# A change to a kernel

A Trainium2 kernel in Tile. Each change is traced through the code before it is run; then its result is given, and at the end why.

## The inputs

From the reference program:

~~~python
kernel_name = 'mk_adj_resnorm_d4_adj_256_372c4f'
~~~

The reference program's inputs, by name, type and shape:

~~~text
x: float32 [4096, 256]
adj: int32 [4096, 4096]
L0_gnn_positions: float32 [4096, 3]
L0_gnn_curv_feats: float32 [4096, 6]
L0_gnn_W: float32 [256, 256]
L0_gnn_a_l: float32 [8, 32]
L0_gnn_a_r: float32 [8, 32]
L0_gnn_Wc: float32 [8, 6]
L0_gnn_gate: float32 []
L1_gnn_W_fc: float32 [256, 256]
L1_gnn_b_fc: float32 [256]
L1_gnn_w_att: float32 [512]
L1_gnn_b_att: float32 []
L2_gnn_W: float32 [4, 256, 64]
L2_gnn_a1: float32 [4, 64]
L2_gnn_a2: float32 [4, 64]
L2_gnn_Wr: float32 [256, 256]
L2_gnn_br: float32 [256]
L2_gnn_gamma: float32 [256]
L2_gnn_beta: float32 [256]
L3_gnn_W0: float32 [256, 256]
L3_gnn_W1: float32 [256, 256]
L3_gnn_a1: float32 [512, 1]
L3_gnn_W2: float32 [256, 256]
L3_gnn_a2: float32 [512, 1]
L3_gnn_W3: float32 [256, 256]
L3_gnn_a3: float32 [512, 1]
~~~

## The kernel

This version passes the check below. Parts that the changes do not touch are left out, as marked.

~~~python
from contextlib import ExitStack
import concourse.bass as bass
import concourse.tile as tile
from concourse import mybir
from concourse._compat import with_exitstack
from concourse.masks import make_identity
F32 = mybir.dt.float32
F32R = mybir.dt.float32r
BF16 = mybir.dt.bfloat16
U8 = mybir.dt.uint8
I32 = mybir.dt.int32
AF = mybir.ActivationFunctionType
ALU = mybir.AluOpType
AX = mybir.AxisListType
PSUM = bass.MemoryType.PSUM
DRAM = bass.MemoryType.DRAM
P = 128
IC = 512
C = 256
EPS = 1e-5
NOT_EDGE = -1e30
SLOT_TILES = [29, 21, 18, 17, 15, 15, 14, 13, 13, 12, 12, 11, 11, 11, 10, 10,
              10, 10, 10, 9, 9, 9, 9, 9, 9, 9, 8, 8, 8, 8, 8, 8]
@with_exitstack
def gnn_stack(ctx: ExitStack, tc: tile.TileContext, a: dict, out: bass.AP):
    nc = tc.nc
    N = out.shape[0]
    NT = N // P
    NIC = N // IC
    ITS = IC // P
    ctx.enter_context(nc.allow_non_contiguous_dma(reason="small parameters and replicated rows"))
    const = ctx.enter_context(tc.tile_pool(name="const", bufs=1))
    carry = ctx.enter_context(tc.tile_pool(name="carry", bufs=2))
    epi = ctx.enter_context(tc.tile_pool(name="epi", bufs=2))
    dram = ctx.enter_context(tc.tile_pool(name="dram", bufs=1, space=DRAM))
    ident = const.tile([P, P], F32, name="ident")
    make_identity(nc, ident)
    ones = const.tile([P, P], F32, name="ones")
    nc.vector.memset(ones, 1.0)
    eps = const.tile([P, 1], F32, name="eps")
    nc.vector.memset(eps, EPS)
    mask_d = dram.tile([NIC, P, NT, IC], U8, name="mask_d")
    def tags(pool, names):
        count = [0]
        def ps(shape, name):
            count[0] += 1
            return pool.tile(shape, F32, name=name, tag=names[count[0] % len(names)])
        return ps
    class Projection:
        def __init__(self, name, nh, scores, nf, w, wt, V=None, f1=None, bias=None, pre=None, extra=None):
            self.name, self.nh, self.nf, self.V, self.f1, self.bias, self.extra = name, nh, nf, V, f1, bias, extra
            self.w, self.wt, self.scores, self.pre = w, wt, scores, pre
            self.f2 = carry.tile([P, NT, nh], F32, name=f"{name}_f2", tag="f2")
            self.xs = carry.tile([P, 2, NT], F32, name=f"{name}_xs", tag="xs")
            self.cs = carry.tile([P, nh, C // nh + 1], F32, name=f"{name}_cs", tag="cs")
        def prepare(self, st, ps):
            self.ps = ps
            nh, nf = self.nh, self.nf
            wp = st.enter_context(tc.tile_pool(name=f"{self.name}_w", bufs=1))
            self.xp = st.enter_context(tc.tile_pool(name=f"{self.name}_x", bufs=2))
            wx = wp.tile([P, 2, C + nf], F32, name="wx")
            nc.gpsimd.dma_start(wx[:, :, 0:C], self.w.rearrange("(k p) o -> p k o", p=P))
            wt = wp.tile([P, 2, C], F32, name="wt")
            nc.gpsimd.dma_start(wt, self.wt.rearrange("(k p) o -> p k o", p=P))
            amat = wp.tile([P, 2, nf], F32, name="amat")
# ... lines 66 to 73 left out
            if self.pre is not None:
                pre = wp.tile([P, 2, C], F32, name="pre")
                nc.gpsimd.dma_start(pre, self.pre.rearrange("(k p) o -> p k o", p=P))
                both = wp.tile([P, 2, C + nf], F32, name="both")
# ... lines 78 to 84 left out
            if self.bias is not None:
                self.bx = wp.tile([P, C + nh], F32, name="bx")
                nc.gpsimd.dma_start(self.bx[:, 0:C], self.bias.partition_broadcast(P))
                bcol = wp.tile([P, 2, 1], F32, name="bcol")
                nc.gpsimd.dma_start(bcol, self.bias.rearrange("(k p o) -> p k o", p=P, o=1))
                wide = wp.tile([P, 2, P], F32, name="bwide")
# ... lines 91 to 95 left out
            if self.extra is not None:
                self.wr = wp.tile([P, 2, C], F32, name="wr")
                nc.gpsimd.dma_start(self.wr, self.extra[0].rearrange("(k p) o -> p k o", p=P))
        def rows(self, T, x):
            nh, ps = self.nh, self.ps
            pt = ps([P, 2, P], "xT_p")
            xT = self.xp.tile([P, 2, P], F32, name="xT")
# ... lines 103 to 126 left out
        def sums(self):
            nh = self.nh
            total = self.xp.tile([P, 2, 1], F32, name="total")
            nc.vector.tensor_reduce(total, self.xs, AX.X, ALU.add)
            wide = self.xp.tile([P, 2, P], F32, name="total_w", bufs=1)
            nc.vector.tensor_copy(wide, total.to_broadcast([P, 2, P]))
            pc = self.ps([P, C], "pc")
            for kt in range(2):
                nc.tensor.matmul(pc, wide[:, kt, :], self.wx[:, kt, 0:C], start=kt == 0, stop=kt == 1)
            nc.vector.memset(self.cs, float(N))
            pc_h, D = pc.rearrange("p (h d) -> p h d", h=nh), C // nh
            if self.bias is None:
                nc.vector.tensor_copy(self.cs[:, :, 0:D], pc_h)
            else:
                nc.vector.scalar_tensor_tensor(self.cs[:, :, 0:D], self.bx[:, 0:C].rearrange("p (h d) -> p h d", h=nh),
                                               float(N), pc_h, ALU.mult, ALU.add)
    def extremes(pool, ps, f2, nh, more=None):
        hl = pool.tile([P, 2 if more is None else 3, nh], F32, name="hl")
# ... lines 145 to 151 left out
        pt = ps([k, P], "spread_p")
        nc.tensor.transpose(pt, hl.rearrange("p a h -> p (a h)"), ident)
        best = pool.tile([k, 1], F32, name="spread_b")
        nc.vector.tensor_reduce(best, pt, AX.X, ALU.max)
        wide = pool.tile([k, P], F32, name="spread_w")
# ... lines 157 to 159 left out
        res = pool.tile([P, hl.shape[1], nh], F32, name="spread_r")
        nc.vector.tensor_copy(res.rearrange("p a h -> p (a h)"), pb)
        return hl, res
    def shifts(pool, high, neg_low, s, name):
        shape = list(high.shape)
        neg_M = pool.tile(shape, F32, name=f"{name}_neg_M")
        nc.vector.tensor_scalar_mul(neg_M, high, -1.0)
        v_shift = pool.tile(shape, F32, name=f"{name}_v_shift")
        nc.vector.tensor_scalar_mul(v_shift, high, -0.75)
        nc.vector.scalar_tensor_tensor(v_shift, neg_low, 0.25, v_shift, ALU.mult, ALU.add)
        sc = pool.tile(shape, F32, name=f"{name}_sc")
        nc.vector.tensor_sub(sc, high, neg_low)
        nc.vector.tensor_scalar_mul(sc, sc, 0.5 * s)
        return neg_M, v_shift, sc
    def row_factors(pool, ps, hl, fT, s, r_d, width, name):
        nh = fT.shape[0]
        ends = pool.tile([nh, 2], F32, name="ends")
        for k in range(2):
            pt = ps([nh, P], "ends_p")
            nc.tensor.transpose(pt, hl[:, k, :], ident)
            nc.vector.tensor_reduce(ends[:, k:k + 1], pt, AX.X, ALU.max)
        neg_M, _, sc = shifts(pool, ends[:, 0:1], ends[:, 1:2], s, name)
        for i in range(0, N, width):
            f = fT[:, i:i + width]
            nc.vector.tensor_scalar(f, f, neg_M, ends[:, 1:2], ALU.max, ALU.min)
            nc.scalar.activation(f, f, AF.Exp, bias=sc, scale=s)
            nc.sync.dma_start(r_d[:, i:i + width], f)
    def moments(y, mv):
        st = epi.tile([P, nc.vector.BN_STATS_DIM], F32, name="bn_st")
        nc.vector.bn_stats(st, y)
        nc.vector.bn_aggr(mv, st)
    def inv_std(mv, rs):
        nc.scalar.activation(rs, mv[:, :, 1], AF.Sqrt, bias=eps)
        nc.vector.reciprocal(rs, rs)
    def normed(dst, y, mv, rs):
        nc.vector.tensor_scalar(dst, y, mv[:, 0:1], rs, ALU.subtract, ALU.mult)
    def elu(o):
        neg = epi.tile([P, C], F32, name="elu_neg")
        nc.vector.tensor_scalar_min(neg, o, 0.0)
        nc.scalar.activation(neg, neg, AF.Exp)
        nc.vector.tensor_scalar_max(o, o, 0.0)
        nc.vector.scalar_tensor_tensor(o, neg, -1.0, o, ALU.add, ALU.add)
    def quotients(num, den, cs, nh, it):
        d = C // nh
        emp = epi.tile([P, 1], F32, name="emp")
        nc.vector.tensor_scalar(emp, den[:, 0, :], 0.0, None, ALU.is_equal)
        fixed = epi.tile([P, nh, d + 1], F32, name="fixed")
        nc.vector.scalar_tensor_tensor(fixed[:, :, 0:d], cs[:, :, 0:d], emp, num, ALU.mult, ALU.add)
        nc.vector.scalar_tensor_tensor(fixed[:, :, d:], cs[:, :, d:], emp, den, ALU.mult, ALU.add)
        rden = epi.tile([P, nh, 1], F32, name="rden")
        nc.vector.reciprocal(rden, fixed[:, :, d:])
        y = epi.tile([P, C], F32, name=f"y{it}", bufs=1)
        nc.vector.tensor_tensor(y.rearrange("p (h d) -> p h d", h=nh), fixed[:, :, 0:d],
                                rden.to_broadcast([P, nh, d]), ALU.mult)
        return y
    def residual_norm(ys, res, dst, i0):
        mv = epi.tile([P, len(ys), 2], F32, name="mv")
        for it, y in enumerate(ys):
            xr = epi.tile([P, C], F32, name="xr")
            nc.sync.dma_start(xr, res[i0 + it * P:i0 + (it + 1) * P, :])
            nc.gpsimd.tensor_add(y, y, xr)
            moments(y, mv[:, it, :])
        rs = epi.tile([P, len(ys)], F32, name="rs")
        inv_std(mv, rs)
        for it, y in enumerate(ys):
            normed(y, y, mv[:, it, :], rs[:, it:it + 1])
            nc.sync.dma_start(dst[i0 + it * P:i0 + (it + 1) * P, :], y)
    def f1_rows(proj, f_d):
        def sink(T, pf):
            f = proj.xp.tile([proj.nh, P], F32, name="f1")
            nc.vector.tensor_copy(f, pf)
            nc.sync.dma_start(f_d[:, T * P:(T + 1) * P], f)
        return sink
    def project_rows(proj, ys, i0):
        for it, y in enumerate(ys):
            proj.rows(i0 // P + it, y)
    H0, D0, CF = 8, 32, 6
    L = 16
    G = P // L
    KF = CF * L
    KD = KF + 1
    VW = H0 * (D0 + 1)
    TW = VW + H0 + KF
    NC = N // P
    BL = 4
    JR = 4
    ON_ACT = 3
    s1 = dram.tile([N, C], F32, name="s1")
    def layer0():
        lin = 1.0 - 0.2
        with ExitStack() as st:
            lp = st.enter_context(tc.tile_pool(name="l0", bufs=1))
            r_d = dram.tile([H0, N], F32, name="r0_d")
            table = dram.tile([N + 1, TW], F32, name="table0")
            cells = a["adjT"].rearrange("j (c i) -> (j c) i", i=P)
            ci = lp.tile([KD, 3, N // L], F32, name="ci")
            nc.vector.memset(ci[KF:KD], 0.0)
            cw = lp.tile([P, NT, H0], F32, name="cw")
            kw = lp.tile([KD, H0, L], F32, name="kw")
            with tc.tile_pool(name="l0_c", bufs=1) as cp, tc.tile_pool(name="l0_cps", bufs=1, space=PSUM) as cps:
                craw = cp.tile([P, N // L // P, KF], F32, name="craw")
                nc.sync.dma_start(craw, a["curv"].rearrange("(a g l) f -> g a (l f)", g=P, l=L))
                cj = cp.tile([CF, N], F32, name="cj")
                nc.sync.dma_start(cj, a["curvT"])
                for k in range(N // L // P):
                    pt = cps.tile([KF, P], F32, name="ci_p")
                    nc.tensor.transpose(pt, craw[:, k, :], ident)
                    nc.vector.tensor_copy(ci[0:KF, 0, k * P:(k + 1) * P], pt)
                nc.vector.tensor_scalar_mul(ci[0:KF, 1, :], ci[0:KF, 0, :], 0.5)
                nc.vector.tensor_scalar_mul(ci[0:KF, 2, :], ci[0:KF, 0, :], -1.0)
                wc = cp.tile([CF, H0], F32, name="wc")
                nc.gpsimd.dma_start(wc, a["L0_WcT"])
                gate = cp.tile([CF, 1], F32, name="gate")
                nc.gpsimd.dma_start(gate, a["L0_gate"][0].partition_broadcast(CF))
                nc.vector.tensor_scalar_mul(wc, wc, gate)
                rep = cp.tile([CF, L, CF], F32, name="rep")
                nc.vector.tensor_copy(rep, ident[0:CF, 0:CF].unsqueeze(1).to_broadcast([CF, L, CF]))
                pj = cps.tile([P, NT, H0], F32, name="cw_p")
                for T in range(NT):
                    nc.tensor.matmul(pj[:, T, :], cj[:, T * P:(T + 1) * P], wc, start=True, stop=True)
                nc.vector.tensor_copy(cw, pj)
                rng = cp.tile([CF, 2], F32, name="rng")
                nc.vector.tensor_reduce(rng[:, 0:1], cj, AX.X, ALU.max)
                nc.vector.tensor_reduce(rng[:, 1:2], cj, AX.X, ALU.min)
                nc.vector.tensor_scalar_mul(rng[:, 1:2], rng[:, 1:2], 0.5)
                nc.vector.tensor_sub(rng[:, 0:1], rng[:, 0:1], rng[:, 1:2])
                pw = cps.tile([KF, H0], F32, name="wc_p")
                nc.tensor.matmul(pw, rep.rearrange("p l f -> p (l f)"), wc, start=True, stop=True)
                wcol = cp.tile([KF, H0], F32, name="wcol")
                nc.vector.tensor_scalar_mul(wcol, pw, 2.0)
                delta = cp.tile([KF, L], F32, name="delta")
                nc.vector.tensor_reduce(delta, ident[0:KF, 0:KF].rearrange("p (l f) -> p l f", f=CF), AX.X, ALU.add)
                nc.vector.tensor_tensor(kw[0:KF], delta.unsqueeze(1).to_broadcast([KF, H0, L]),
                                        wcol.unsqueeze(2).to_broadcast([KF, H0, L]), ALU.mult)
                part = cp.tile([CF, 2, H0, 1], F32, name="wc_part")
                nc.vector.tensor_scalar(part[:, 0, :, 0], wc, 2.0, 0.0, ALU.mult, ALU.max)
                nc.vector.tensor_scalar(part[:, 1, :, 0], wc, 2.0, 0.0, ALU.mult, ALU.min)
                wide = cp.tile([CF, 2, H0, L], F32, name="wc_wide")
                nc.vector.tensor_copy(wide, part.to_broadcast([CF, 2, H0, L]))
                pc = cps.tile([1, H0 * L], F32, name="pc")
                for k in range(2):
                    nc.tensor.matmul(pc, rng[:, k:k + 1], wide[:, k].rearrange("p h l -> p (h l)"), start=k == 0, stop=k == 1)
                neg_pc = cp.tile([1, H0 * L], F32, name="neg_pc")
                nc.vector.tensor_scalar_mul(neg_pc, pc, -1.0)
                nc.sync.dma_start(kw[KF:KD].rearrange("p h l -> p (h l)"), neg_pc)
            kw_flat = kw.rearrange("p h l -> p (h l)")
            far = lp.tile([P, P], BF16, name="far")
            nc.vector.tensor_scalar_mul(far, ident, NOT_EDGE)
            ones_b = lp.tile([P, P], BF16, name="ones_b")
            nc.vector.memset(ones_b, 1.0)
            zeros = lp.tile([P, IC], BF16, name="zeros")
            nc.vector.memset(zeros, 0.0)
            upto = lp.tile([P, P], BF16, name="upto")
            nc.gpsimd.affine_select(upto, ones_b, pattern=[[1, P]], compare_op=ALU.is_ge, fill=0.0, base=0,
                                    channel_multiplier=-1)
            count_i = lp.tile([P, P], I32, name="count_i")
            nc.gpsimd.iota(count_i, pattern=[[1, P]], base=0, channel_multiplier=0)
            count = lp.tile([P, P], BF16, name="count")
            nc.vector.tensor_copy(count, count_i)
            tiles = lp.tile([P, NT], BF16, name="tiles")
            nc.vector.tensor_scalar_add(tiles, count[:, 0:NT], -float(NT))
            row_i = lp.tile([P, 1], I32, name="row_i")
            nc.gpsimd.iota(row_i, pattern=[[0, 1]], base=0, channel_multiplier=1)
            row = lp.tile([P, 1], F32, name="row")
            nc.vector.tensor_copy(row, row_i)
            go_on = lp.tile([P, BL, NT], F32, name="go_on")
            nc.vector.memset(go_on, 1.0)
            nc.vector.memset(go_on[:, :, 0:1], 0.0)
            sizes = lp.tile([P, NC], F32, name="sizes")
            adj_pool = st.enter_context(tc.tile_pool(name="l0_adj", bufs=2))
            lists = st.enter_context(tc.tile_pool(name="l0_list", bufs=2))
            pool = st.enter_context(tc.tile_pool(name="l0_ps", bufs=1, space=PSUM))
            ps = tags(pool, ["pa", "pb"])
            def edges(c):
                ai = adj_pool.tile([P, N], I32, name="ai")
                nc.sync.dma_start(ai, a["adj"][c * P:(c + 1) * P, :])
                ab = adj_pool.tile([P, N], BF16, name="ab")
                for k in range(2):
                    half = slice(k * N // 2, (k + 1) * N // 2)
                    nc.scalar.activation(ab[:, half], ai[:, half], AF.Relu)
                return ab
            def flags(f, k, ab):
                pf = ps([P, NT], "flags")
                for T in range(NT):
                    nc.tensor.matmul(pf[:, T:T + 1], ab[:, T * P:(T + 1) * P], ones_b[:, 0:1], start=True, stop=True)
                nc.vector.tensor_scalar(f[:, k, :], pf, 0.0, None, ALU.is_gt)
            def places(c0, f):
                flat = f.rearrange("p b t -> p (b t)")
                upto_p = ps([P, BL * NT], "upto_p")
                nc.tensor.matmul(upto_p, upto, flat, start=True, stop=True)
                total_p = ps([P, BL * NT], "total_p")
                nc.tensor.matmul(total_p, ones_b, flat, start=True, stop=True)
                x = lists.tile([P, BL * NT], F32, name="place")
                nc.vector.tensor_tensor_scan(x, go_on.rearrange("p b t -> p (b t)"), total_p, 0.0, ALU.mult, ALU.add)
                nc.vector.tensor_copy(sizes[:, c0:c0 + BL], x.rearrange("p (b t) -> p b t", b=BL)[:, :, NT - 1])
                nc.vector.tensor_sub(x, x, total_p)
                nc.vector.tensor_add(x, x, upto_p)
                nc.vector.tensor_mul(x, x, flat)
                xi = lists.tile([P, 3, BL * NT], I32, name="place_i")
                nc.vector.tensor_scalar_add(xi[:, 0], x, -1.0)
                nc.vector.tensor_single_scalar(xi[:, 1], xi[:, 0], 7, op=ALU.arith_shift_right)
                nc.vector.tensor_single_scalar(xi[:, 2], xi[:, 0], P - 1, op=ALU.bitwise_and)
                at = lists.tile([P, 2, BL, NT], BF16, name="place_b", bufs=3)
                nc.vector.tensor_copy(at.rearrange("p k b t -> p k (b t)"), xi[:, 1:])
                return at
            def listed(c, at, b):
                A = SLOT_TILES[c]
                here = lists.tile([P, NT, P], BF16, name="here")
                nc.vector.tensor_tensor(here, count.unsqueeze(1).to_broadcast([P, NT, P]),
                                        at[:, 1, b, :].unsqueeze(2).to_broadcast([P, NT, P]), ALU.is_equal)
                rhs = lists.tile([P, NT, 2, A], BF16, name="rhs")
                nc.vector.tensor_tensor(rhs[:, :, 1, :], count[:, 0:A].unsqueeze(1).to_broadcast([P, NT, A]),
                                        at[:, 0, b, :].unsqueeze(2).to_broadcast([P, NT, A]), ALU.is_equal)
                nc.vector.tensor_tensor(rhs[:, :, 0, :], rhs[:, :, 1, :], tiles.unsqueeze(2).to_broadcast([P, NT, A]),
                                        ALU.mult)
                nc.vector.tensor_scalar_mul(rhs[:, :, 1, :], rhs[:, :, 1, :], row)
                pl = ps([P, 2, A], "list_p")
                for T in range(NT):
                    nc.tensor.matmul(pl, here[:, T, :], rhs[:, T], start=T == 0, stop=T == NT - 1)
                x = lists.tile([P, 2, A], F32, name="list")
                nc.vector.tensor_copy(x, pl)
                nc.vector.scalar_tensor_tensor(x[:, 0], x[:, 0], float(P), x[:, 1], ALU.mult, ALU.add)
                idx = lists.tile([P, 2, A], I32, name="idx", bufs=BL + 2)
                nc.vector.tensor_scalar_add(idx[:, 0], x[:, 0], float(N))
                nc.vector.tensor_scalar(x[:, 1], x[:, 0], float(N), float(N - 1), ALU.add, ALU.min)
                nc.vector.tensor_scalar(idx[:, 1], x[:, 1], float(NC), float(c), ALU.mult, ALU.add)
                return idx
            fs = {}
            ats = {}
            idxs = {}
            def list_step(c):
                if c + 2 * BL < NC:
                    k, b = divmod(c + 2 * BL, BL)
                    if b == 0:
                        fs[k] = lists.tile([P, BL, NT], BF16, name="f")
                    flags(fs[k], b, edges(c + 2 * BL))
                    if b == BL - 1:
                        ats[k] = places(k * BL, fs.pop(k))
                if 0 <= c + BL < NC:
                    k, b = divmod(c + BL, BL)
                    idxs[c + BL] = listed(c + BL, ats[k], b)
            for c in range(-2 * BL, -BL):
                list_step(c)
            with ExitStack() as pr:
                pp = pr.enter_context(tc.tile_pool(name="l0_pro", bufs=1))
                xp = pr.enter_context(tc.tile_pool(name="l0_px", bufs=4))
                pps = pr.enter_context(tc.tile_pool(name="l0_pps", bufs=5, space=PSUM))
                def ps_p(shape, name):
                    return pps.tile(shape, F32, name=name, tag="p")
                V = pp.tile([P, NT, TW], F32, name="V0")
                by_head = V[:, :, 0:VW].rearrange("p t (h d) -> p t h d", h=H0)
                nc.vector.memset(by_head[:, :, :, D0:], 1.0)
                curv = pp.tile([P, NT, 1, CF], F32, name="curv")
                nc.sync.dma_start(curv[:, :, 0, :], a["curv"].rearrange("(t p) f -> p t f", p=P))
                nc.vector.tensor_copy(V[:, :, VW + H0:].rearrange("p t (l f) -> p t l f", f=CF),
                                      curv.to_broadcast([P, NT, L, CF]))
                none = pp.tile([1, TW], F32, name="none")
                nc.vector.memset(none, 0.0)
                nc.sync.dma_start(table[N:N + 1, :], none)
                scores = []
                for h in range(H0):
                    kt, p0 = divmod(h * D0, P)
                    scores.append((kt, p0, D0, h, a["L0_a_r"][h:h + 1, :].rearrange("o d -> d o")))
                    scores.append((kt, p0, D0, H0 + h, a["L0_a_l"][h:h + 1, :].rearrange("o d -> d o")))
                fT = pp.tile([H0, N], F32, name="fT0")
                proj = Projection("p0", H0, scores, 2 * H0, a["L0_Wio"], a["L0_Woi"],
                                  V=lambda T: by_head[:, T, :, 0:D0], f1=lambda T, pf: nc.vector.tensor_copy(fT[:, T * P:(T + 1) * P], pf))
                proj.prepare(pr, ps_p)
                for T in range(NT):
                    xt = xp.tile([P, C], F32, name="xt")
                    nc.sync.dma_start(xt, a["x"][T * P:(T + 1) * P, :])
                    proj.rows(T, xt)
                proj.sums()
                f2, csb = proj.f2, proj.cs
                with tc.tile_pool(name="l0_st", bufs=1) as sp:
                    g = sp.tile([P, NT, H0], F32, name="g0")
# ... lines 436 to 440 left out
                    v = sp.tile([P, NT, H0], F32, name="v0")
                    for h in range(H0):
                        nc.scalar.activation(v[:, :, h], g[:, :, h], AF.Exp, bias=v_shift[:, h:h + 1])
                        nc.scalar.activation(V[:, :, VW + h], f2[:, :, h], AF.Exp, bias=sc[:, h:h + 1], scale=-lin)
                    for T in range(NT):
                        nc.vector.tensor_tensor(by_head[:, T], by_head[:, T],
                                                v[:, T, :].unsqueeze(2).to_broadcast([P, H0, D0 + 1]), ALU.mult)
                        nc.sync.dma_start(table[T * P:(T + 1) * P, :], V[:, T, :])
                    row_factors(sp, ps_p, hl, fT, lin, r_d, N, "l0r")
            for c in range(-BL, 0):
                list_step(c)
            two = st.enter_context(tc.tile_pool(name="l0_two", bufs=2))
            three = st.enter_context(tc.tile_pool(name="l0_three", bufs=3))
            got = st.enter_context(tc.tile_pool(name="l0_got", bufs=10))
            ps_acc = st.enter_context(tc.tile_pool(name="l0_acc", bufs=2, space=PSUM))
            ps_s = st.enter_context(tc.tile_pool(name="l0_s", bufs=2, space=PSUM))
            def mask_bytes(k):
                j, ic = divmod(k, NIC)
                ai = two.tile([P, IC], I32, name="at")
                nc.sync.dma_start(ai, a["adjT"][j * P:(j + 1) * P, ic * IC:(ic + 1) * IC])
                mb = two.tile([P, IC], U8, name="mb")
                nc.vector.tensor_scalar(mb, ai, 0.0, None, ALU.is_gt)
                nc.sync.dma_start(mask_d[ic, :, j, :], mb)
            class Block:
                def __init__(self, c, t0, n, idx):
                    self.c, self.t0, self.n = c, t0, n
                    self.rows, self.far = [], []
                    for k in range(t0, t0 + n):
                        g = got.tile([P, TW], F32, name="g")
                        m = got.tile([P, P], I32, name="m")
                        if idx is None:
                            nc.sync.dma_start(g, table[k * P:(k + 1) * P, :])
                            nc.sync.dma_start(m, a["adjT"][k * P:(k + 1) * P, c * P:(c + 1) * P])
                        else:
                            nc.gpsimd.indirect_dma_start(g[:, :], None, table[:, :],
                                                         bass.IndirectOffsetOnAxis(ap=idx[:, 0, k:k + 1], axis=0))
                            nc.gpsimd.indirect_dma_start(m[:, :], None, cells,
                                                         bass.IndirectOffsetOnAxis(ap=idx[:, 1, k:k + 1], axis=0))
                        self.rows.append(g)
                        self.far.append(m)
                def differences(self):
                    n = self.n * P
                    pt = ps([KF, JR * P], "cj_p")
                    for k, g in enumerate(self.rows):
                        nc.tensor.transpose(pt[:, k * P:(k + 1) * P], g[:, VW + H0:], ident)
                    cj = two.tile([KD, JR * P], F32, name="cj")
                    nc.vector.memset(cj[KF:KD, :], 1.0)
                    nc.scalar.copy(cj[0:KF, 0:n], pt[:, 0:n])
                    self.d = two.tile([KD, G, JR * P], F32, name="d")
                    for g in range(G):
                        k = self.c * G + g
                        if g < G - ON_ACT:
                            nc.vector.tensor_scalar(self.d[:, g, 0:n], cj[:, 0:n], ci[:, 0, k:k + 1], ci[:, 1, k:k + 1],
                                                    ALU.max, ALU.subtract)
                        else:
                            nc.scalar.activation(self.d[:, g, 0:n], cj[:, 0:n], AF.Relu, bias=ci[:, 2, k:k + 1])
                def pair_terms(self, k):
                    ne = three.tile([P, P], BF16, name="ne")
                    nc.scalar.activation(ne, self.far[k], AF.Relu, bias=1.0, scale=-1.0)
                    by_group = ne.rearrange("p (g l) -> p g l", l=L)
                    s = ps_s.tile([P, G, H0, L], F32, name="s")
                    for q in range(0, G, 4):
                        nc.tensor.matmul(s[:, q:q + 4], far,
                                         by_group[:, q:q + 4].unsqueeze(2).to_broadcast([P, 4, H0, L]),
                                         start=True, stop=False)
                        for g in range(q, q + 4):
                            nc.tensor.matmul(s[:, g], self.d[:, g, k * P:(k + 1) * P], kw_flat, start=False, stop=g == q + 3)
                    e = three.tile([P, H0, P], F32, name="e")
                    nc.scalar.activation(e.rearrange("p h (g l) -> p g h l", l=L), s, AF.Exp)
                    return e
            def chunk(c, n, idx, after):
                R = two.tile([P, H0, P], F32, name="R0")
                nc.sync.dma_start(R, r_d[:, c * P:(c + 1) * P].partition_broadcast(P))
                acc = ps_acc.tile([P, H0 // 2, P], F32, name="acc0")
                nc.tensor.matmul(acc, zeros[0:1, 0:P], zeros[0:1, :], start=True, stop=False)
                for t0 in range(0, n, JR):
                    blk = Block(c, t0, min(JR, n - t0), idx)
                    blk.differences()
                    for k in range(blk.n):
                        e = blk.pair_terms(k)
                        g = blk.rows[k]
                        for h in range(H0):
                            nc.vector.scalar_tensor_tensor(e[:, h, :], R[:, h, :], g[:, VW + h:VW + h + 1], e[:, h, :],
                                                           ALU.max, ALU.mult)
                        for h in range(H0):
                            o = 64 * (h % 2)
                            nc.tensor.matmul(acc[o:o + D0 + 1, h // 2, :], g[:, h * (D0 + 1):(h + 1) * (D0 + 1)], e[:, h, :],
                                             start=False, stop=t0 + k == n - 1 and h >= H0 - 2)
                        after()
                sb = two.tile([97, H0 // 2, P], F32, name="sb0")
                nc.any.tensor_copy(sb, acc[0:97])
                pt = ps([P, H0 // 2, P], "sums0")
                for q in range(H0 // 2):
                    nc.tensor.transpose(pt[:, q, 0:97], sb[:, q, :], ident[0:97, 0:97])
                sums = pt.rearrange("p q (b d) -> p (q b) d", b=2)
                return quotients(sums[:, :, 0:D0], sums[:, :, D0:D0 + 1], csb, H0, c % ITS)
            todo = iter(range(NT * NIC))
            def convert():
                k = next(todo, None)
                if k is not None:
                    mask_bytes(k)
            ys = []
            for c in range(NC):
                list_step(c)
                ys.append(chunk(c, SLOT_TILES[c], idxs.pop(c), convert))
                if len(ys) == ITS:
                    residual_norm(ys, a["x"], s1, (c + 1 - ITS) * P)
                    ys = []
            for k in todo:
                mask_bytes(k)
            room = lp.tile([P, NC], F32, name="room")
            for c in range(NC):
                nc.vector.memset(room[:, c:c + 1], float(SLOT_TILES[c] * P))
            nc.vector.tensor_sub(sizes, sizes, room)
            worst = lp.tile([P, 1], F32, name="worst")
            nc.vector.tensor_reduce(worst, sizes, AX.X, ALU.max)
            over = lp.tile([P, 1], I32, name="over")
            nc.vector.tensor_scalar(over, worst, 0.0, None, ALU.is_gt)
            with tc.If(nc.values_load(over[0:1, 0:1], min_val=0, max_val=1) > 0):
                ys = []
                for c in range(NC):
                    ys.append(chunk(c, NT, None, lambda: None))
                    if len(ys) == ITS:
                        residual_norm(ys, a["x"], s1, (c + 1 - ITS) * P)
                        ys = []
    layer0()
    TG = 4
    def masks(pool, ic, nk, T):
        m = pool.tile([P, nk, TG, IC], U8, name="mask")
        for k in range(nk):
            nc.sync.dma_start(m[:, k], mask_d[ic + k, :, T:T + TG, :])
        return m
    def wide_accumulators(pool):
        return [pool.tile([P, C + 2], F32, name="acc", bufs=6) for _ in range(ITS)]
    def wide_quotients(acc, cs):
        return [quotients(t[:, 0:C].unsqueeze(1), t[:, C:C + 1].unsqueeze(1), cs, 1, it) for it, t in enumerate(acc)]
    def vector_scores(pairs):
        return [(kt, 0, P, col, vec[kt * P:(kt + 1) * P, :]) for col, vec in pairs for kt in range(2)]
    s2 = dram.tile([N, C], F32, name="s2")
    s3 = dram.tile([N, C], F32, name="s3")
    V1_d = dram.tile([NT, P, C], F32, name="V1_d")
    with ExitStack() as st:
        xp = st.enter_context(tc.tile_pool(name="l1_px", bufs=4))
        pool = st.enter_context(tc.tile_pool(name="l1_pps", bufs=1, space=PSUM))
        stage = {}
        def staged(T):
            stage[T] = xp.tile([P, 1, C], F32, name="staged")
            return stage[T]
        p1 = Projection("p1", 1, vector_scores([(0, a["L1_w_att"][C:].rearrange("(c o) -> c o", o=1))]), 1,
                        a["L1_Wio"], a["L1_Woi"], V=staged, bias=a["L1_b_fc"])
        p1.prepare(st, tags(pool, [f"p{k}" for k in range(6)]))
        for T in range(NT):
            xt = xp.tile([P, C], F32, name="xt")
            nc.sync.dma_start(xt, s1[T * P:(T + 1) * P, :])
            p1.rows(T, xt)
            nc.gpsimd.dma_start(V1_d[T], stage.pop(T)[:, 0, :])
        p1.sums()
    va = ctx.enter_context(tc.tile_pool(name="va", bufs=1))
    H2, D2 = 4, C // 4
    def layer1(proj, nxt):
        with ExitStack() as st:
            lp = st.enter_context(tc.tile_pool(name="l1", bufs=1))
            two = st.enter_context(tc.tile_pool(name="l1_two", bufs=2))
            work = st.enter_context(tc.tile_pool(name="l1_work", bufs=4))
            pool = st.enter_context(tc.tile_pool(name="l1_ps", bufs=1, space=PSUM))
# ... lines 606 to 608 left out
            v = lp.tile([P, NT], F32, name="v")
            nc.scalar.activation(v, proj.f2[:, :, 0], AF.Exp, bias=v_shift)
            Vp = lp.tile([P, NT, 2, C + 2], F32R, name="Vp")
            for T in range(NT):
                V = work.tile([P, C + 2], F32, name="V")
                nc.sync.dma_start(V[:, 0:C], V1_d[T])
                nc.vector.memset(V[:, C:], 1.0)
                nc.vector.tensor_scalar_mul(V, V, v[:, T:T + 1])
                nc.scalar.copy(Vp[:, T, 0, :], V)
                nc.vector.tensor_sub(Vp[:, T, 1, :], V, Vp[:, T, 0, :])
            for ic in range(NIC):
                acc = wide_accumulators(pool)
                for T in range(NT):
                    if T % TG == 0:
                        m = masks(work, ic, 1, T)
                    w = work.tile([P, IC], F32R, name="w")
                    nc.any.tensor_copy(w, m[:, 0, T % TG, :])
                    for it in range(ITS):
                        for k in range(2):
                            nc.tensor.matmul(acc[it], w[:, it * P:(it + 1) * P], Vp[:, T, k, :],
                                             start=T == 0 and k == 0, stop=T == NT - 1 and k == 1)
                if ic == 0:
                    nxt.prepare(st, ps)
                ys = wide_quotients(acc, proj.cs)
                residual_norm(ys, s1, s2, ic * IC)
                project_rows(nxt, ys, ic * IC)
            nxt.sums()
    vp = ctx.enter_context(tc.tile_pool(name="l2_vec", bufs=1))
    res_d = dram.tile([N, C], F32, name="l2_res")
    gamma = vp.tile([P, C], F32, name="gamma")
    nc.gpsimd.dma_start(gamma, a["L2_gamma"].partition_broadcast(P))
    beta = vp.tile([P, C], F32, name="beta")
    nc.gpsimd.dma_start(beta, a["L2_beta"].partition_broadcast(P))
    br = vp.tile([P, C], F32, name="br")
    nc.gpsimd.dma_start(br, a["L2_br"].partition_broadcast(P))
    def residual(T, pr):
        r = epi.tile([P, C], F32, name="xr")
        nc.vector.tensor_add(r, pr, br)
        nc.gpsimd.dma_start(res_d[T * P:(T + 1) * P, :], r)
    def layer2(proj, f_d, V, nxt):
        nk, s = 2, 1.0 - 0.2
        W = nk * IC
        with ExitStack() as st:
            lp = st.enter_context(tc.tile_pool(name="l2", bufs=1))
            two = st.enter_context(tc.tile_pool(name="l2_two", bufs=2))
            work = st.enter_context(tc.tile_pool(name="l2_work", bufs=3))
            pool = st.enter_context(tc.tile_pool(name="l2_ps", bufs=1, space=PSUM))
            ps = tags(pool, ["pa", "pb"])
            r_d = dram.tile([H2, N], F32, name="l2_r")
            hl, fs = extremes(lp, ps, proj.f2, H2)
            _, v_shift, sc = shifts(lp, fs[:, 0, :], fs[:, 1, :], s, "l2")
            with tc.tile_pool(name="l2_f", bufs=1) as fp:
                fT = fp.tile([H2, N], F32, name="fT2")
                nc.sync.dma_start(fT, f_d)
                row_factors(fp, ps, hl, fT, s, r_d, W, "l2r")
            v = lp.tile([P, NT, H2], F32, name="v")
            t_ = lp.tile([P, NT, H2], F32, name="t_")
# ... lines 666 to 668 left out
            for T in range(NT):
                nc.vector.tensor_tensor(V[:, T], V[:, T], v[:, T, :].unsqueeze(2).to_broadcast([P, H2, D2 + 1]),
                                        ALU.mult)
            num = [[pool.tile([P, IC], F32, name=f"num{q}{k}") for k in range(nk)] for q in range(H2 // 2)]
            den = [pool.tile([P, IC], F32, name=f"den{k}") for k in range(nk)]
            for k in range(nk):
                nc.vector.memset(den[k], 0.0)
            for ic in range(NIC // nk):
                i0 = ic * W
                R = two.tile([P, H2, nk, IC], F32, name="R")
                nc.sync.dma_start(R.rearrange("p h k i -> p h (k i)"), r_d[:, i0:i0 + W].partition_broadcast(P))
                for T in range(NT):
                    if T % TG == 0:
                        m = masks(work, ic * nk, nk, T)
                    ws = []
                    for h in range(H2):
                        w = work.tile([P, nk, IC], F32, name="w", bufs=8)
                        nc.vector.scalar_tensor_tensor(w, R[:, h], t_[:, T, h:h + 1], m[:, :, T % TG, :], ALU.max, ALU.mult)
                        ws.append(w)
                    edge = dict(start=T == 0, stop=T == NT - 1)
                    for q in range(H2 // 2):
                        for k in range(nk):
                            for e in range(2):
                                nc.tensor.matmul(num[q][k][e * D2:(e + 1) * D2, :], V[:, T, 2 * q + e, 0:D2],
                                                 ws[2 * q + e][:, k], **edge)
                    for k in range(nk):
# ... lines 695 to 699 left out
                for k in range(nk):
                    sb = lp.tile([P, H2 // 2 + 1, IC], F32, name=f"sb{k}")
# ... lines 702 to 704 left out
                for k in range(nk):
# ... lines 706 to 708 left out
                        pt = ps([P, H2 // 2 + 1, P], "pt")
# ... lines 710 to 713 left out
                    mv = epi.tile([P, ITS, 2], F32, name="mv")
                    for it, y in enumerate(ys):
                        elu(y)
                        r = epi.tile([P, C], F32, name="xr")
# ... lines 718 to 720 left out
                    rs = epi.tile([P, ITS], F32, name="rs")
# ... lines 722 to 729 left out
    def layer3(n, proj, f_d, V, nxt):
        s = 1.0 - 0.01
        with ExitStack() as st:
            lp = st.enter_context(tc.tile_pool(name=f"l3_{n}", bufs=1))
            two = st.enter_context(tc.tile_pool(name=f"l3_{n}_two", bufs=2))
            work = st.enter_context(tc.tile_pool(name=f"l3_{n}_work", bufs=4))
            pool = st.enter_context(tc.tile_pool(name=f"l3_{n}_ps", bufs=1, space=PSUM))
# ... lines 737 to 739 left out
            v = lp.tile([P, NT], F32, name="v")
            t_ = lp.tile([P, NT], F32, name="t_")
            nc.scalar.activation(v, proj.f2[:, :, 0], AF.Exp, bias=v_shift)
            nc.scalar.activation(t_, proj.f2[:, :, 0], AF.Exp, bias=sc, scale=-s)
            for ic in range(NIC):
                i0 = ic * IC
                R = two.tile([P, IC], F32, name="R")
# ... lines 747 to 750 left out
                for T in range(NT):
# ... lines 752 to 755 left out
                    w = work.tile([P, IC], F32, name="w")
# ... lines 757 to 776 left out
    V2 = va.tile([P, NT, H2, D2 + 1], F32, name="V2", tag="V")
    nc.vector.memset(V2[:, :, :, D2:], 1.0)
    f2_d = dram.tile([H2, N], F32, name="f2_d")
# ... lines 780 to 783 left out
    vb = ctx.enter_context(tc.tile_pool(name="vb", bufs=1))
    def third(n, pool):
        V = pool.tile([P, NT, C + 1], F32, name=f"V3_{n}", tag="V")
        nc.vector.memset(V[:, :, C:], 1.0)
        att = a[f"L3_a{n}"]
        proj = Projection(f"p3_{n}", 1, vector_scores([(0, att[C:]), (1, att[0:C])]), 2, a[f"L3_W{n}io"], a[f"L3_W{n}oi"],
                          V=lambda T: V[:, T, 0:C].unsqueeze(1), pre=a["L3_W0oi"] if n == 1 else None)
        f_d = dram.tile([1, N], F32, name=f"f3_{n}_d")
        proj.f1 = f1_rows(proj, f_d)
        return proj, V, f_d
# ... lines 794 to 799 left out
def kernel(**inputs):
# ... lines 801 to 837 left out
    aps = {
        k: nc.dram_tensor(f"in_{k}", v.shape, mybir.dt.from_np(v.dtype), kind="ExternalInput").ap()
        for k, v in arrays.items()
    }
    out = nc.dram_tensor("out", g["x"].shape, F32, kind="ExternalOutput").ap()
# ... lines 843 to 847 left out
~~~

## The check

Each version is built for the chip and then run in the instruction-level simulator with its race detector on. The run must end, and the outputs must be finite and agree with the reference within bounds. A version can fail by a data race, a semaphore race, a deadlock, NaN or inf, wrong values, a read of memory that it has not written, or a refusal by the build. The simulator fills memory that was never written with NaN and refuses most reads of bytes that still belong to an earlier tile. Tile gives a tile its slot at its first write; tiles of one tag take their slots in the order in which the code first writes them, while other ready work may be reordered; a deadlock over slots is found when the kernel is built.

## Change 1, to the kernel above

~~~diff
--- before.py
+++ after.py
@@ -393,13 +393,17 @@
                     if b == 0:
                         fs[k] = lists.tile([P, BL, NT], BF16, name="f")
                     flags(fs[k], b, edges(c + 2 * BL))
+                    yield
                     if b == BL - 1:
                         ats[k] = places(k * BL, fs.pop(k))
+                        yield
                 if 0 <= c + BL < NC:
                     k, b = divmod(c + BL, BL)
                     idxs[c + BL] = listed(c + BL, ats[k], b)
+                    yield
             for c in range(-2 * BL, -BL):
-                list_step(c)
+                for _ in list_step(c):
+                    pass
             with ExitStack() as pr:
                 pp = pr.enter_context(tc.tile_pool(name="l0_pro", bufs=1))
                 xp = pr.enter_context(tc.tile_pool(name="l0_px", bufs=4))
@@ -448,10 +452,11 @@
                         nc.sync.dma_start(table[T * P:(T + 1) * P, :], V[:, T, :])
                     row_factors(sp, ps_p, hl, fT, lin, r_d, N, "l0r")
             for c in range(-BL, 0):
-                list_step(c)
+                for _ in list_step(c):
+                    pass
             two = st.enter_context(tc.tile_pool(name="l0_two", bufs=2))
             three = st.enter_context(tc.tile_pool(name="l0_three", bufs=3))
-            got = st.enter_context(tc.tile_pool(name="l0_got", bufs=10))
+            got = st.enter_context(tc.tile_pool(name="l0_got", bufs=12))
             ps_acc = st.enter_context(tc.tile_pool(name="l0_acc", bufs=2, space=PSUM))
             ps_s = st.enter_context(tc.tile_pool(name="l0_s", bufs=2, space=PSUM))
             def mask_bytes(k):
@@ -483,17 +488,19 @@
                     pt = ps([KF, JR * P], "cj_p")
                     for k, g in enumerate(self.rows):
                         nc.tensor.transpose(pt[:, k * P:(k + 1) * P], g[:, VW + H0:], ident)
-                    cj = two.tile([KD, JR * P], F32, name="cj")
-                    nc.vector.memset(cj[KF:KD, :], 1.0)
+                    cj = cjs[self.turn]
                     nc.scalar.copy(cj[0:KF, 0:n], pt[:, 0:n])
                     self.d = two.tile([KD, G, JR * P], F32, name="d")
+                    yield
                     for g in range(G):
                         k = self.c * G + g
-                        if g < G - ON_ACT:
+                        if g % 3 < 2 and g < G - 1:
                             nc.vector.tensor_scalar(self.d[:, g, 0:n], cj[:, 0:n], ci[:, 0, k:k + 1], ci[:, 1, k:k + 1],
                                                     ALU.max, ALU.subtract)
                         else:
                             nc.scalar.activation(self.d[:, g, 0:n], cj[:, 0:n], AF.Relu, bias=ci[:, 2, k:k + 1])
+                        if g == G // 2 - 1:
+                            yield
                 def pair_terms(self, k):
                     ne = three.tile([P, P], BF16, name="ne")
                     nc.scalar.activation(ne, self.far[k], AF.Relu, bias=1.0, scale=-1.0)
@@ -508,44 +515,89 @@
                     e = three.tile([P, H0, P], F32, name="e")
                     nc.scalar.activation(e.rearrange("p h (g l) -> p g h l", l=L), s, AF.Exp)
                     return e
-            def chunk(c, n, idx, after):
-                R = two.tile([P, H0, P], F32, name="R0")
-                nc.sync.dma_start(R, r_d[:, c * P:(c + 1) * P].partition_broadcast(P))
-                acc = ps_acc.tile([P, H0 // 2, P], F32, name="acc0")
-                nc.tensor.matmul(acc, zeros[0:1, 0:P], zeros[0:1, :], start=True, stop=False)
-                for t0 in range(0, n, JR):
-                    blk = Block(c, t0, min(JR, n - t0), idx)
-                    blk.differences()
-                    for k in range(blk.n):
+            class Rows:
+                def __init__(self, c):
+                    self.R = two.tile([P, H0, P], F32, name="R0")
+                    nc.sync.dma_start(self.R, r_d[:, c * P:(c + 1) * P].partition_broadcast(P))
+                    self.acc = ps_acc.tile([P, H0 // 2, P], F32, name="acc0")
+                    nc.tensor.matmul(self.acc, zeros[0:1, 0:P], zeros[0:1, :], start=True, stop=False)
+                def weights(self, g, e):
+                    for h in range(H0):
+                        nc.vector.scalar_tensor_tensor(e[:, h, :], self.R[:, h, :], g[:, VW + h:VW + h + 1], e[:, h, :],
+                                                       ALU.max, ALU.mult)
+                def add(self, g, e, last):
+                    for h in range(H0):
+                        o = 64 * (h % 2)
+                        nc.tensor.matmul(self.acc[o:o + D0 + 1, h // 2, :], g[:, h * (D0 + 1):(h + 1) * (D0 + 1)], e[:, h, :],
+                                         start=False, stop=last and h >= H0 - 2)
+                def quotients(self, it):
+                    sb = two.tile([97, H0 // 2, P], F32, name="sb0")
+                    nc.any.tensor_copy(sb, self.acc[0:97])
+                    pt = ps([P, H0 // 2, P], "sums0")
+                    for q in range(H0 // 2):
+                        nc.tensor.transpose(pt[:, q, 0:97], sb[:, q, :], ident[0:97, 0:97])
+                    sums = pt.rearrange("p q (b d) -> p (q b) d", b=2)
+                    return quotients(sums[:, :, 0:D0], sums[:, :, D0:D0 + 1], csb, H0, it)
+            def attention(sizes_of, idx_of, beside):
+                plan = [(c, t0, min(JR, n - t0), n) for c, n in enumerate(sizes_of) for t0 in range(0, n, JR)]
+                blocks = {}
+                ys = []
+                due = []
+                def block(b):
+                    if b < len(plan) and b not in blocks:
+                        c, t0, n, _ = plan[b]
+                        blocks[b] = Block(c, t0, n, idx_of(c))
+                        blocks[b].turn = b % len(cjs)
+                        blocks[b].parts = blocks[b].differences()
+                def end(c, rows):
+                    ys.append(rows.quotients(c % ITS))
+                    if len(ys) == ITS:
+                        residual_norm(ys, a["x"], s1, (c + 1 - ITS) * P)
+                        ys.clear()
+                def sums(rows, g, e, last, c):
+                    rows.add(g, e, last)
+                    if last:
+                        end(c, rows)
+                rows = None
+                for b, (c, t0, n, size) in enumerate(plan):
+                    if t0 == 0:
+                        rows, work = Rows(c), beside(c)
+                    block(b)
+                    block(b + 1)
+                    blk = blocks.pop(b)
+                    for _ in blk.parts:
+                        pass
+                    for k in range(n):
                         e = blk.pair_terms(k)
-                        g = blk.rows[k]
-                        for h in range(H0):
-                            nc.vector.scalar_tensor_tensor(e[:, h, :], R[:, h, :], g[:, VW + h:VW + h + 1], e[:, h, :],
-                                                           ALU.max, ALU.mult)
-                        for h in range(H0):
-                            o = 64 * (h % 2)
-                            nc.tensor.matmul(acc[o:o + D0 + 1, h // 2, :], g[:, h * (D0 + 1):(h + 1) * (D0 + 1)], e[:, h, :],
-                                             start=False, stop=t0 + k == n - 1 and h >= H0 - 2)
-                        after()
-                sb = two.tile([97, H0 // 2, P], F32, name="sb0")
-                nc.any.tensor_copy(sb, acc[0:97])
-                pt = ps([P, H0 // 2, P], "sums0")
-                for q in range(H0 // 2):
-                    nc.tensor.transpose(pt[:, q, 0:97], sb[:, q, :], ident[0:97, 0:97])
-                sums = pt.rearrange("p q (b d) -> p (q b) d", b=2)
-                return quotients(sums[:, :, 0:D0], sums[:, :, D0:D0 + 1], csb, H0, c % ITS)
+                        while due:
+                            sums(*due.pop())
+                        rows.weights(blk.rows[k], e)
+                        due.append((rows, blk.rows[k], e, t0 + k == size - 1, c))
+                        if b + 1 in blocks:
+                            next(blocks[b + 1].parts, None)
+                        next(work, None)
+                    if t0 + n == size:
+                        for _ in work:
+                            pass
+                while due:
+                    sums(*due.pop())
+            cjs = [lp.tile([KD, JR * P], F32, name=f"cj{k}") for k in range(2)]
+            for cj in cjs:
+                nc.vector.memset(cj[KF:KD, :], 1.0)
             todo = iter(range(NT * NIC))
-            def convert():
-                k = next(todo, None)
-                if k is not None:
+            def beside(c):
+                for _ in list_step(c):
+                    k = next(todo, None)
+                    if k is not None:
+                        mask_bytes(k)
+                    yield
+                while True:
+                    k = next(todo, None)
+                    if k is None or k * NC >= (c + 1) * NT * NIC:
+                        return
                     mask_bytes(k)
-            ys = []
-            for c in range(NC):
-                list_step(c)
-                ys.append(chunk(c, SLOT_TILES[c], idxs.pop(c), convert))
-                if len(ys) == ITS:
-                    residual_norm(ys, a["x"], s1, (c + 1 - ITS) * P)
-                    ys = []
+                    yield
+            attention(SLOT_TILES, lambda c: idxs[c], beside)
             for k in todo:
                 mask_bytes(k)
             room = lp.tile([P, NC], F32, name="room")
@@ -557,12 +609,7 @@
             over = lp.tile([P, 1], I32, name="over")
             nc.vector.tensor_scalar(over, worst, 0.0, None, ALU.is_gt)
             with tc.If(nc.values_load(over[0:1, 0:1], min_val=0, max_val=1) > 0):
-                ys = []
-                for c in range(NC):
-                    ys.append(chunk(c, NT, None, lambda: None))
-                    if len(ys) == ITS:
-                        residual_norm(ys, a["x"], s1, (c + 1 - ITS) * P)
-                        ys = []
+                attention([NT] * NC, lambda c: None, lambda c: iter(()))
     layer0()
     TG = 4
     def masks(pool, ic, nk, T):
~~~

### Trace

1. The diff, hunk by hunk.
 - `list_step` becomes a generator with yields after `flags`, `places` and `listed`; the two prologue loops drain it.
 - `l0_got` grows from 10 to 12 buffers for each of tags `g` and `m`.
 - `differences` becomes a generator, takes `cj` from `cjs[self.turn]`, and moves to ACT the groups 2, 5 and 7.
 - `chunk` is replaced by `Rows` (`R0`, `acc0`, `sb0`, `sums0`) and `attention`, which prefetches block b+1 and delays each accumulation by one pair through `due`.
 - `cjs` are two `[97, 512]` F32 tiles in `lp`, with row 96 set once.
 - `convert` is replaced by `beside(c)`, which interleaves list work and `mask_bytes` into `mask_d`.
 - The `tc.If` branch calls `attention` with `NT` tiles per chunk.

2. Sizes. `SLOT_TILES` has 32 entries and the loop indexes it with c below `NC`. With NC = 32, N = 4096, NT = 32, NIC = 8 and `todo` runs over 0..255. All list generators are consumed: `for _ in list_step(c): pass` in the prologue, and `beside` is drained by `for _ in work: pass` at the last block of a chunk. The prologue leaves `idxs[0..3]`.

3. Is an index list ready for a prefetched block? At chunk 0's last block (t0 = 28, n = 1), `block(b + 1)` reads `idxs[1]`, made in the prologue. During chunk c, `listed(c + 4)` is made and drained, so c+1 always exists. The tag `idx` has 6 slots; list c+4 reuses the slot of list c-2, whose gathers were all traced earlier. `place_b` has 3 slots: at c = 3, `places` makes k = 2, and k = 0 has no reader after c = -1. The lists close here.

4. Can the gather slots deadlock? At the start of iteration b+1, `due` holds one row of block b, block b+1 holds up to 4 and block b+2 takes up to 4: 9 live against 12. The row of block b-1 in `due` was flushed by `while due: sums(*due.pop())` in iteration b. `e` has 3 slots: `pair_terms` writes a new one while one waits in `due`, so 2 are live. No cycle appears.

5. `cj` and `d`. Block b uses `cjs[b % 2]` and one of two `d` slots. Block b+1 starts `differences` after the first pair of block b has been traced, writing the other `cj` and the `d` slot of block b-1, whose `self.d` matmuls were traced in iteration b-1. Block b's own reads of its `cj` were completed in trace order by `for _ in blk.parts`. Tile tracks these accesses and orders the reuse. Row 96 is written by `nc.vector.memset(cj[KF:KD, :], 1.0)` before `attention` is called, and ACT rewrites only rows 0..95. The columns read are 0:n, as written. A one-tile block (n = 1) gives only one `next` for its successor; the drain finishes that successor's remaining parts.

6. Does moving groups between engines change values? VectorE gives max(cj, ci) - ci/2 and ACT gives max(cj - ci, 0). They differ by ci/2, which after `kw` adds a term depending only on row i and head. Each group g is a fixed set of rows i, and every tile j of those rows uses the same form, so the term multiplies numerator and denominator alike and cancels in `quotients`. Row 96 gives max(1, 0) - 0 = 1 and relu(1 + 0) = 1. The split closes arithmetically.

7. PSUM. `Rows(c + 1)` opens its `acc0` while the last addition to chunk c waits in `due`. Two slots suffice, since chunk c-1 was evacuated during chunk c. Each `acc0` has its own bank, so its `start=True` clears no bits of the other; the Trainium skill's PSUM page puts the zero region at one 2 KiB bank. `s` is 8*8*16*4 = 4096 bytes, 2 banks by 2 buffers; with `acc0` at 2 and `pa`, `pb` at 2 the total stays at 8. No `pa`/`pb` tile is live across a yield: `flags`, `places` and `listed` evacuate first, and `differences` copies `pt` before its first yield.

8. SBUF. `g` is 368*4 = 1472 bytes and `m` 512, so two more of each add 3968. The two `cj` tiles move 4096 bytes from `two` to `lp`. A rough sum of the main phase is near 197,000 bytes, against about 212,992 usable, so space is not the suspect. All operand memories and start partitions (0, 64, 96) are those already used, and ACT and VectorE handle the same operand kinds.

9. Is every mask byte still written? `mask_d[ic, :, j, :]` is written only by `mask_bytes(k)` with `j, ic = divmod(k, NIC)`. The old `convert` called `mask_bytes(k)` for every k it drew. The new tail reads:
 `k = next(todo, None)`
 `if k is None or k * NC >= (c + 1) * NT * NIC: return`
 The draw comes before the limit test. Chunk 0: list step 0 yields twice (flags for 8, list for 4), so k = 0 and 1 are converted. The tail converts 2..7. It draws k = 8, where 8*32 = 256 >= 256, and returns without `mask_bytes(8)`. Chunk 0 has 29 pairs and a final drain, so that return is certainly reached.

10. Does a later trip recover k = 8? Chunk 1 draws 9 and 10 in the list part, converts through 15, then draws 16: 16*32 = 512 >= 512, dropped. A middle trip, c = 15: three yields at most, then up to 127, and 128 is dropped. At c = 30, k = 248 is drawn and dropped; at c = 31 the draws 249..255 are below 256 and the iterator ends. The later `for k in todo: mask_bytes(k)` finds it exhausted. Lost: k = 8, 16, ..., 248, i.e. ic = 0 with j = 1..31.

11. Who reads those blocks? `masks` loads `mask_d[ic + k, :, T:T + TG, :]`, and `layer1` at ic = 0 reads j = 0..31, of which 31 were never written. `nc.any.tensor_copy(w, m[:, 0, T % TG, :])` turns the bytes into matmul weights. `layer2` reads the same ic = 0 for its `w`. The `tc.If` branch does not write `mask_d`.

12. What shows? `mask_d` is U8, and an unsigned byte has no NaN code: whatever filler the bytes hold converts to a finite number from 0 to 255. Tile does see writes to the same tensor, so the read has earlier writers. The first 512 destination rows of layer 1 then sum with filler weights for 31 of 32 source tiles, and the quotient and norm remain finite.

13. Weighing. Slots, turns, index lists, PSUM and the engine split close. The dropped k values occur on every schedule. The underlying event is a read of unwritten DRAM, so a report as such a read is the rival outcome; with byte data the NaN fill cannot show itself, and wrong finite values in the output are the more likely form. The forecast is a failure by wrong values.

Verdict before the run: it gives wrong values (chance of passing: 3 in 100).

### Result

The version read memory that it had not written, or went out of bounds.

~~~text
RuntimeError: Attempt to read data for DRAM tensor mask_d_75 accessed memory that's partially uninitialized
~~~

## Trying a fix

Steps 9 and 10 found it: the 31 values of `k` that `beside` draws and drops leave blocks of `mask_d`, the message's `mask_d_75`, partially uninitialized. A repair must convert every drawn `k`; testing the limit afterwards, inside `beside`, does this and keeps the pacing.

~~~diff
--- before.py
+++ after.py
@@ -594,8 +594,10 @@
                 while True:
                     k = next(todo, None)
-                    if k is None or k * NC >= (c + 1) * NT * NIC:
+                    if k is None:
                         return
                     mask_bytes(k)
                     yield
+                    if (k + 1) * NC >= (c + 1) * NT * NIC:
+                        return
             attention(SLOT_TILES, lambda c: idxs[c], beside)
             for k in todo:
~~~

Chunk 0 now converts 0..7 and stops because 8 * 32 reaches 256, chunk 1 starts at 8, and chunk 31 ends with 255, so all 256 blocks are written once. No tile or slot is added, and each chunk has more pairs than conversions. The remaining risk is a second fault in the new pipeline, such as a race or wrong values, that the refused read hid; the trace's other counts make that unlikely. Chance of passing: 93 in 100.

The patched version passed the check.

The run confirms the cure: every block of `mask_d` is written before `layer1` reads it, with no order added and the change kept. It does not test the new pipeline's other hunks one by one, and the patched version was not run on a chip. The forecast's "each chunk has more pairs than conversions" is false for chunks 26 to 31, which have 8 of each; the final drain of `work` would finish any rest.

## Why change 1 failed

The deciding rule is the check's own: no read of memory that was not written. Before the change, `convert` tested only for `None`, and `for k in todo:` took whatever was left, so no drawn index could be lost.

A chip (not run) would be harmed too: `layer1` would use leftover DRAM bytes as edge weights for 31 of 32 source tiles in the first 512 destination rows.

The trace in hindsight. Steps 9 to 11 hold.

Step 12 went wrong. It argued that "an unsigned byte has no NaN code", so the filler would pass as finite numbers and reach the output. That assumes the simulator detects unwritten memory only through NaN. The check lists "a read of memory that it has not written" as a failure of its own, and the run shows that such a read of this U8 DRAM tensor is refused. Step 12's remark that the tensor has earlier writers does not help either, since they wrote other blocks.

Step 13 named the read of unwritten DRAM as the rival and ranked it second. It should have come first, because the load in `masks` precedes every use of its bytes.

Step 1 also misstates the split. Groups 5 and 7 were already on ScalarE; the change moves group 2 to it and group 6 to VectorE.

To carry over. When work is shared out from one iterator under a quota, check whether the item that fails the quota test has already been consumed, and list the blocks lost. If a later load covers such a block, forecast a refused read at that load, even for a byte dtype.
